# A change to a kernel

A Trainium2 kernel in raw Bass. Each change is traced through the code before it is run; then its result is given, and at the end why.

## The inputs

From the reference program:

~~~python
kernel_name = 'mk_vit_tower_cls_d2_tok_img512_r4_736758'
~~~

The reference program's inputs, by name, type and shape:

~~~text
x: float32 [64, 3, 176, 208]
cls_tok: float32 [1, 1, 128]
L0_tok_W: float32 [128, 768]
L0_tok_b: float32 [128]
L0_tok_cls_token: float32 [1, 1, 128]
L0_tok_pos_emb: float32 [1, 144, 1]
L0_attn_W_phi: float32 [8, 128, 16]
L0_attn_b_phi: float32 [8, 16]
L0_attn_W_e: float32 [8, 16, 16]
L0_attn_b_e: float32 [8, 16]
L0_attn_W_g: float32 [8, 16, 128]
L0_attn_g_bias: float32 [1, 128]
L0_attn_W_psi: float32 [8, 128, 16]
L0_attn_b_psi: float32 [8, 16]
L0_attn_W_h: float32 [8, 16, 128]
L0_attn_h_bias: float32 [1, 128]
L0_ffn_W: float32 [64, 128]
L0_ffn_B_param: float32 [64, 128]
L0_ffn_attn_cos: float32 [64, 128]
L0_ffn_attn_sin: float32 [64, 128]
L0_ffn_proj_cos_w: float32 [128, 64]
L0_ffn_proj_sin_w: float32 [128, 64]
L1_attn_Wq: float32 [128, 64]
L1_attn_bq: float32 [64]
L1_attn_Wk: float32 [128, 64]
L1_attn_bk: float32 [64]
L1_attn_Wv: float32 [128, 128]
L1_attn_bv: float32 [128]
L1_attn_gamma: float32 [128]
L1_attn_beta: float32 [128]
L1_ffn_ln1_g: float32 [128]
L1_ffn_ln1_b: float32 [128]
L1_ffn_Wq: float32 [128, 128]
L1_ffn_bq: float32 [128]
L1_ffn_Wk: float32 [128, 128]
L1_ffn_bk: float32 [128]
L1_ffn_Wv: float32 [128, 128]
L1_ffn_bv: float32 [128]
L1_ffn_Wo: float32 [128, 128]
L1_ffn_bo: float32 [128]
L1_ffn_gate_W: float32 [128, 8]
L1_ffn_gate_b: float32 [8]
L1_ffn_W1: float32 [8, 128, 512]
L1_ffn_b1: float32 [8, 512]
L1_ffn_W2: float32 [8, 512, 128]
L1_ffn_b2: float32 [8, 128]
~~~

## The kernel

This version passes the check below. Parts that the changes do not touch are left out, as marked.

~~~python
from contextlib import ExitStack
import numpy as np
import concourse.bass as bass
from concourse import mybir
ALU = mybir.AluOpType
ACT = mybir.ActivationFunctionType
F32 = mybir.dt.float32
I32 = mybir.dt.int32
I16 = mybir.dt.int16
AX = mybir.AxisListType.X
B, C, IH, IW = 64, 3, 176, 208
PS = 16
PW, PH = IH // PS, IW // PS
NPATCH = PW * PH
N = NPATCH + 2
D = 128
IMGS = 4
CHUNKS = B // IMGS
T = IMGS * N
HALF = T // 2
TT = 116
NT = T // TT
QA = 73
QB = N - QA
QS = ((0, QA), (QA, QB))
H, HD = 8, 16
E, FF = 8, 512
FC = FF // 128
DA = 64
NW = 64
NJ = 4
NI = NW // NJ
LUT = 1024
EPS = 1e-5
MASKED = -1e30
MAGIC = 12582912.0
LR_SCALE = H / (N * D)
TO_LUT = float(np.float32(LUT / (2.0 * np.pi)))
FROM_LUT = float(np.float32(2.0 * np.pi / LUT))
KB = 3
ROW = 2 * D + 2
MT = 256
TOKENS = B * N
REGION = TOKENS + MT
TILES = (TOKENS + E * (MT - 1)) // MT
TILES += -TILES % 4
NOWHERE = 16384
MINUS_PI = -3.1415925
TICKS = 2 * NI
EMB_PE = tuple(f"emb{m}" for m in range(IMGS))
EMB_DVE = ("cls", "emb01", "emb23")
FRONT_PE = ("h0", "x1T", "zg0", "zg1", "cross", "pT", "qT", "attn", "x2T")
FRONT_ACT = ("h0", "x1Ta", "x1Tb", "pT", "qT0", "qT1", "qT2", "qT3", "x2Ta", "x2Tb")
FRONT_DVE = ("bn1", "ln1", "x1", "zg0a", "zg0b", "zg1a", "zg1b", "masked", "wnew", "bnew", "h1", "bn2", "ln2", "x2")
FRONT_POOL = ("eps1", "rstd1", "hb", "eps2", "rstd2", "h1hold")
TRIG_DVE = tuple(f"{s}{g}" for g in range(NI) for s in ("k", "add", "and"))
TRIG_ACT = (*(f"{s}{g}" for g in range(NI) for s in ("cos", "sin")), "csT", "silu")
TRIG_PE = (*(f"{s}{g}" for g in range(NI) for s in ("mmcos", "mmsin")), "proj")
TRIG_POOL = ("h2",)
NORM_DVE = ("bn3", "ln3", "x3")
NORM_POOL = ("eps3", "rstd3", "hb3")
def softmax_steps(name):
    steps = []
    for i in range(IMGS):
        steps += [f"{name}0_{i}", f"{name}1_{i}"] + ([f"pv_{i - 1}"] if i else []) + [f"{name}2_{i}", f"{name}3_{i}"]
    return (*steps, f"pv_{IMGS - 1}")
BACK_PE = ("x3T", "q3", "k3", "s3", "v3a", "v3b", "pTa", "oT", "o3", "x4T", "q4", "k4", "v4",
           *(f"{s}_{r}" for r in range(2 * IMGS) for s in ("s4a", "s4b", "mT")), *softmax_steps("st"), "o4", "onT", "wo")
BACK_ACT = ("x3Ta", "x3Tb", "q3", "k3", "v3a", "v3b", "e3", "pTa", "pTb", "oT", "x4Ta", "x4Tb",
            "q4a", "q4b", "k4a", "k4b", "v4a", "v4b", *softmax_steps("exp"), "onTa", "onTb")
BACK_DVE = ("mask3a", "mask3b", "max3", "sub3", "sum3", "rec3", "p3", "y3",
            "bny", "lny", "zy", "h3", "bn4", "ln4", "x4",
            *(f"s4{h}_{r}" for r in range(2 * IMGS) for h in "ab"), "qm0", "qm1", "rsum", "on")
BACK_POOL = ("epsy", "rstdy", "eps4", "rstd4", "x4b", "kM")
ROUTE_PE = ("tT", "gate", "rank")
ROUTE_ACT = ("tTa", "tTb", "gexp")
ROUTE_DVE = ("y4", "bn5", "ln5", "z5", "t5", "glog", "gmax", "gsub",
             "gsum", "gemax", "grec", "gmask", "gscore", "gsmax", "goh", "gw",
             "slots", "slot", "pos", "index", "token", "next", "run")
ROUTE_POOL = ("eps5", "rstd5")
def value(steps, name, chunk):
    return chunk * len(steps) + steps.index(name) + 1
def need(engine, sem, steps, name, chunk):
    v = value(steps, name, chunk)
    if not isinstance(v, int) or v > 0:
        engine.wait_ge(sem, v)
def vit_tower(nc, x, cls_tok, tok_W, tok_b, tok_cls, tok_pos, W_phi, b_phi, W_e, b_e, W_g, g_bias, W_psi, b_psi,
              W_h, h_bias, ffn_W, ffn_B, ffn_cos, ffn_sin, pcos, psin, Wq3, bq3, Wk3, bk3, Wv3, bv3, gamma3, beta3,
              ln_g, ln_b, Wq4, bq4, Wk4, bk4, Wv4, bv4, Wo4, bo4, gate_W, gate_b, W1, b1, W2, b2, out, expert_rows,
              b1_cols):
    with ExitStack() as ctx:
        def sb(name, shape, dt=F32):
            return ctx.enter_context(nc.sbuf_tensor(name, shape, dt))
        def sem(name):
            return ctx.enter_context(nc.semaphore(name))
# ... lines 96 to 135 left out
        gate_row = sb("gate_row", [128, E])
        b1c = sb("b1c", [128, E, FC])
        before = sb("before", [TT, 128])
        patches = sb("patches", [2 * C * PS, 2, PW, IW])
        h0T = sb("h0T", [D, IMGS, N])
        h0_tok = sb("h0_tok", [TT, NT, D])
        hb_tok = h0_tok
        x1_room = sb("x1_room", [128, NT * D])
        x1_tok = x1_room[0:TT].rearrange("p (t d) -> p t d", t=NT)
        x1T = h0T[:, :, :].rearrange("d i n -> d (i n)")
        zg = sb("zg", [QA, 2, IMGS, 256])
        wnew = sb("wnew", [128, IMGS, 128])
        bnew = sb("bnew", [128, IMGS])
        pT = sb("pT", [128, T])
        tT = pT
        qT = x1T
        h1_tok = sb("h1_tok", [TT, NT, D])
        h1_hold = sb("h1_hold", [TT, NT, D])
        x2T = sb("x2T", [D, T])
        kbuf = sb("kbuf", [D, KB, 2, NJ, T], I16)
        trig_buf = sb("trig_buf", [D, 2, 2, NJ, T])
        trig = trig_buf[:, 0]
# ... lines 158 to 162 left out
        hid = sb("hid", [128, H * T])
        hidf = hid[:, :]
        q3T, k3T, oT, pTa = (hidf[0:n, T * i:T * i + T] for i, n in enumerate((128, 128, D, QA)))
        pTb = hidf[0:QB, 4 * T:4 * T + IMGS * QB]
        v3 = hidf[0:QA, 5 * T:5 * T + 2 * IMGS * D].rearrange("p (a i d) -> p a i d", a=2, i=IMGS)
        kM = hidf.rearrange("p (h k) -> p h k", h=H)
        q4T = sb("q4T", [128, 2, T])
        onT = q4T[:, 0]
        k4T = sb("k4T", [128, 2, T])
        o4T = k4T
        s3 = sb("s3", [QA, 2, IMGS, N])
        e3 = hidf[0:QA, 0:2 * IMGS * N].rearrange("p (a i k) -> p a i k", a=2, i=IMGS)
        p4 = [trig[0:QA, b].rearrange("p j k -> p (j k)").rearrange("p (t g j k) -> p t g j k", t=2, g=2, j=NJ)
              for b in range(2)]
        xT = sb("xT", [D, T])
        m3 = sb("m3", [QA, 2 * IMGS])
        sum3 = sb("sum3", [QA, 2 * IMGS])
        rec3 = sb("rec3", [QA, 2 * IMGS])
        y_tok = sb("y_tok", [TT, NT, D])
        z_tok = on_tok = y_tok
# ... lines 183 to 212 left out
        TB = 4
        tailf = [trig_buf[:, k].rearrange("p a j k -> p (a j k)") for k in range(2)]
        def tail(b, at, n):
            return tailf[b // 2][:, at + n * (b % 2):at + n * (b % 2) + n]
        tail_w = [tail(b, 0, 1024) for b in range(TB)]
        tail_rows = [tail(b, 2048, 2 * ROW).rearrange("p (a c) -> p a c", a=2) for b in range(TB)]
        tail_b2 = [tail(b, 3088, D) for b in range(TB)]
        tail_b1 = [tail(b, 3344, FC) for b in range(TB)]
        tail_tT = [tail(b, 3352, MT) for b in range(2)]
        tail_hid = [hidf[:, 1024 * b:1024 * b + 1024].rearrange("p (f k) -> p f k", f=FC) for b in range(2)]
        tail_out = [hidf[:, 2048 + MT * b:2048 + MT * b + MT].rearrange("p (a d) -> p a d", a=2) for b in range(2)]
        tail_ids = sb("tail_ids", [128, 2, 2], I32)
        pad_rows = sb("pad_rows", [128, ROW])
        pad_at = sb("pad_at", [128, 2])
        pad_slot = sb("pad_slot", [128, 2, E])
        pad_index = sb("pad_index", [128, 2, E], I32)
        region = sb("region", [1, E])
        cum = sb("cum", [1, E])
# ... lines 231 to 233 left out
        where = sb("where", [1, 4])
        where_i = sb("where_i", [1, TB, 2], I32)
        psum = ctx.enter_context(nc.psum_tensor("psum", [128, 8, 512], F32))
        acc_ps = psum[:, 0:2, :]
        fr = psum[:, 2:4, :]
        bk = psum[:, 4:8, :]
        fr_tok = fr[0:TT].rearrange("p a b -> p (a b)")[:, 0:NT * D]
        fr_flat = fr.rearrange("p a b -> p (a b)")
        bk_flat = bk.rearrange("p a b -> p (a b)")
        acc_flat = acc_ps.rearrange("p a b -> p (a b)")
        tile_hid_ps = bk[:, 0:2].rearrange("p a (f k) -> p (a f) k", f=2)
        tile_T_ps = [fr[:, b, 0:MT] for b in range(2)]
        tile_mm_ps = [bk[:, 2 + b, 0:MT] for b in range(2)]
        loaded_w = sem("weights_loaded")
        copied_w = sem("patch_weights_copied")
        su_pool = sem("setup_pool")
        su_dve = sem("setup_dve")
        su_pe = sem("setup_pe")
        su_act = sem("setup_act")
        x_loaded = [sem(f"{p}_images_loaded") for p in ("even", "odd")]
        e_pe, e_dve = sem("embed_pe"), sem("embed_dve")
        f_pe, f_act, f_dve, f_pool = sem("front_pe"), sem("front_act"), sem("front_dve"), sem("front_pool")
        t_pe, t_act, t_dve, t_pool = sem("trig_pe"), sem("trig_act"), sem("trig_dve"), sem("trig_pool")
        b_pe, b_act, b_dve, b_pool = sem("back_pe"), sem("back_act"), sem("back_dve"), sem("back_pool")
        n_dve, n_pool = sem("norm_dve"), sem("norm_pool")
        r_pe, r_act, r_dve, r_pool = sem("route_pe"), sem("route_act"), sem("route_dve"), sem("route_pool")
        routed = sem("rows_routed")
        scratch_set = sem("scratch_set")
        padded_at = sem("padding_rows_placed")
        tile_at, tile_loaded = sem("tile_placed"), [sem(f"tile_{b}_loaded") for b in range(TB)]
        tile_T, tile_tT = sem("tile_transposed"), sem("tile_transposed_out")
        tile_hid, tile_gelu, tile_mm = sem("tile_hidden"), sem("tile_gelu"), sem("tile_product")
        tile_ids, tile_done, tile_sum, place = sem("tile_tokens"), sem("tile_done"), sem("tile_sum"), sem("placing")
        stored = sem("stored")
        def row(ap, n=128):
            return ap.unsqueeze(0).to_broadcast([n, *ap.shape])
        W_all = W_g.rearrange("h e w -> (h e) w")
        loads = [
            (tokw_in, tok_W), (addend[:, 2:N], row(tok_pos[0, 1:NPATCH + 1, 0])),
            (su_col[:, 0:1], tok_b.unsqueeze(1)), (su_col[:, 1:2], cls_tok[0, 0].unsqueeze(1)),
# ... lines 274 to 308 left out
        LOADED = 16 * (len(loads) + len(padded))
        ZEROED = 6
        out_rows = out.rearrange("b n d -> (b n) d")
        dve_waited, pool_waited, sp_waited = sem("dve_waited"), sem("pool_waited"), sem("sync_waited")
        def take_waits(engine, waited):
            engine.sem_inc(waited, 1)
        def loads_of_tile(k, b):
            return 80 * (k // TB + 1) if isinstance(k, int) else 80 // TB * (k - b) + 80
        block = ctx.enter_context(nc.Block())
        @block.sync
        def _(sp):
            def load(m, c):
                if m < 2:
                    need(sp, e_pe, EMB_PE, f"emb{m + 2}", c - 1)
                else:
                    need(sp, e_pe, EMB_PE, f"emb{m - 2}", c)
                for q in range(2):
                    for ch in range(C):
                        at = C * PS * q + PS * ch
                        sp.dma_start(patches[at:at + PS, m % 2, :, 0:IW - q],
                                     x[IMGS * c + m, ch, :, q:IW].rearrange("(w r) k -> r w k", r=PS)
                                     ).then_inc(x_loaded[m % 2], 16)
            def body(i):
                for m in range(IMGS):
                    load(m, i + 2)
            load(0, 0)
            load(1, 0)
            with nc.allow_non_contiguous_dma(reason="bias columns, once"):
                for dst, src in loads:
                    sp.dma_start(dst, src).then_inc(loaded_w, 16)
            sp.wait_ge(su_dve, ZEROED)
            for dst, src in padded:
                sp.dma_start(dst, src).then_inc(loaded_w, 16)
            sp.wait_ge(su_act, 2)
            sp.dma_start(patch_w[C * PS:].rearrange("p a d -> p (a d)"), odd_w).then_inc(copied_w, 16)
            load(2, 0)
            load(3, 0)
            for m in range(IMGS):
                load(m, 1)
            with nc.allow_non_contiguous_dma(reason="16 bytes a partition, once"):
                sp.dma_start(b1_cols.rearrange("e p k -> p e k"), b1c[:, :, :]).then_inc(scratch_set, 16)
            sp.wait_ge(su_dve, SU_DVE)
            for a in range(2):
                sp.dma_start(expert_rows[E * REGION + 128 * a:E * REGION + 128 * a + 128],
# ... lines 353 to 355 left out
            with sp.Fori(2, CHUNKS - 2) as i:
                body(i)
            def load_tile(k, b, first):
                if not first:
                    sp.wait_ge(tile_mm, k - TB + 1)
                    take_waits(sp, sp_waited)
                    sp.wait_ge(tile_done, k - TB + 1)
                    take_waits(sp, sp_waited)
                sp.wait_ge(tile_at, k + 1)
                take_waits(sp, sp_waited)
                start = sp.value_load(where_i[0:1, b, 0:1], min_val=0, max_val=E * REGION)
                e = sp.value_load(where_i[0:1, b, 1:2], min_val=0, max_val=E - 1)
                loaded = tile_loaded[b]
                sp.dma_start(tail_rows[b], expert_rows[bass.ds(start, MT)].rearrange("(a p) c -> p a c", a=2)
                             ).then_inc(loaded, 16)
                sp.dma_start(tail_w[b][:, 0:FF], W1[bass.ds(e, 1)].rearrange("e d f -> d (e f)")).then_inc(loaded, 16)
                sp.dma_start(tail_w[b][:, FF:].rearrange("p (k d) -> p k d", k=FC),
                             W2[bass.ds(e, 1)].rearrange("e (k p) d -> p (e k) d", p=128)).then_inc(loaded, 16)
                sp.dma_start(tail_b1[b], b1_cols[bass.ds(e, 1)].rearrange("e p k -> p (e k)")).then_inc(loaded, 16)
                sp.dma_start(tail_b2[b], b2[bass.ds(e, 1)].to_broadcast([128, D])).then_inc(loaded, 16)
            sp.wait_ge(scratch_set, 48)
            sp.wait_ge(routed, 80 * CHUNKS + 16 * 2 * E)
            for b in range(TB):
                load_tile(b, b, True)
            with sp.Fori(1, TILES // TB) as i:
                for b in range(TB):
                    load_tile(TB * i + b, b, False)
            sp.wait_ge(stored, 32 * TILES)
        @block.gpsimd
        def _(pool):
            nc.gpsimd.memset(ident[:, :], 0.0).then_inc(su_pool, 1)
            nc.gpsimd.memset(block_mask[:, :], 1.0).then_inc(su_pool, 1)
            nc.gpsimd.memset(maskA[:, :], 0.0).then_inc(su_pool, 1)
            nc.gpsimd.memset(maskB[:, :], 0.0).then_inc(su_pool, 1)
# ... lines 390 to 399 left out
            for e in range(E):
                nc.gpsimd.memset(run[:, e:e + 1], float(REGION * e)).then_inc(su_pool, 1)
                nc.gpsimd.memset(region[:, e:e + 1], float(REGION * e)).then_inc(su_pool, 1)
            pool.wait_ge(su_pool, 6 + E + 5 + 2 * E)
            nc.gpsimd.affine_select(out=before[:, :], in_=before[:, :], compare_op=ALU.is_gt, fill=0.0, base=0,
                                    pattern=[[1, 128]], channel_multiplier=-1).then_inc(su_pool, 1)
# ... lines 406 to 408 left out
            nc.gpsimd.affine_select(out=bm, in_=bm, compare_op=ALU.is_ge, fill=0.0, base=0,
                                    pattern=[[-HD, H], [0, HD]], channel_multiplier=1).then_inc(su_pool, 1)
            pool.wait_ge(su_pool, 14 + 3 * E)
            nc.gpsimd.affine_select(out=bm, in_=bm, compare_op=ALU.is_ge, fill=0.0, base=HD - 1,
                                    pattern=[[HD, H], [0, HD]], channel_multiplier=-1).then_inc(su_pool, 1)
            nc.gpsimd.affine_select(out=maskA[:, :], in_=maskA[:, :], compare_op=ALU.is_ge, fill=MASKED, base=0,
                                    pattern=[[-1, QA]], channel_multiplier=1).then_inc(su_pool, 1)
            nc.gpsimd.affine_select(out=maskB[:, :], in_=maskB[:, :], compare_op=ALU.is_ge, fill=MASKED, base=QA,
                                    pattern=[[-1, N]], channel_multiplier=1).then_inc(su_pool, 1)
            nc.gpsimd.affine_select(out=head_mask[:, :], in_=head_mask[:, :], compare_op=ALU.is_ge, fill=0.0, base=0,
                                    pattern=[[-32, NJ]], channel_multiplier=1).then_inc(su_pool, 1)
            for g in range(2):
                nc.gpsimd.affine_select(out=head_neg[:, g], in_=head_neg[:, g], compare_op=ALU.not_equal, fill=-1.0,
                                        base=-HD - g, pattern=[[-32, NJ]], channel_multiplier=1).then_inc(su_pool, 1)
            pool.wait_ge(su_pool, 20 + 3 * E)
            nc.gpsimd.affine_select(out=head_mask[:, :], in_=head_mask[:, :], compare_op=ALU.is_ge, fill=0.0,
                                    base=HD - 1, pattern=[[32, NJ]], channel_multiplier=-1).then_inc(su_pool, 1)
            def ln(sem_in, steps_in, name, eps, c, sem_out, steps_out):
                need(pool, sem_in, steps_in, "ln" + name, c)
                take_waits(pool, pool_waited)
                nc.gpsimd.tensor_scalar(ve[name][:, :], mv[name][:, :, 1], EPS, 1.0, ALU.add,
                                        ALU.mult).then_inc(sem_out, 1)
                need(pool, sem_out, steps_out, "eps" + name, c)
                nc.gpsimd.tensor_tensor(rstd[name][:, :], ve[name][:, :], minus_half[:, :],
                                        ALU.pow).then_inc(sem_out, 1)
            def front(tick, c):
                if tick == 5:
                    ln(f_dve, FRONT_DVE, "1", EPS, c, f_pool, FRONT_POOL)
                if tick == 8:
                    need(pool, f_act, FRONT_ACT, "h0", c)
                    need(pool, f_dve, FRONT_DVE, "x1", c)
                    nc.gpsimd.tensor_tensor(hb_tok[:, :, :], h0_tok[:, :, :],
                                            hbias_row[0:TT].unsqueeze(1).to_broadcast([TT, NT, D]),
                                            ALU.add).then_inc(f_pool, 1)
                if tick == 13:
                    ln(f_dve, FRONT_DVE, "2", EPS, c, f_pool, FRONT_POOL)
            def hold(c):
                need(pool, f_dve, FRONT_DVE, "ln2", c)
                need(pool, t_pool, TRIG_POOL, "h2", c - 1)
                take_waits(pool, pool_waited)
                nc.gpsimd.tensor_copy(h1_hold[:, :, :], h1_tok[:, :, :]).then_inc(f_pool, 1)
            def trig_end(c):
                need(pool, t_act, TRIG_ACT, "silu", c)
                need(pool, f_pool, FRONT_POOL, "h1hold", c)
                nc.gpsimd.tensor_tensor(h2_tok[:, :, :], h1_hold[:, :, :], silu_tok[:, :, :],
                                        ALU.add).then_inc(t_pool, 1)
            def back(tick, c):
# ... lines 456 to 469 left out
                if tick == 18:
                    need(pool, b_act, BACK_ACT, "k4b", c)
                    take_waits(pool, pool_waited)
                    for h in range(H):
                        g, j = h // NJ, h % NJ
# ... lines 475 to 477 left out
            def route(tick, c):
                if tick == 9:
                    need(pool, r_dve, ROUTE_DVE, "run", c)
                    take_waits(pool, pool_waited)
                    for t in range(NT):
                        nc.gpsimd.indirect_dma_start(
                            out=expert_rows, out_offset=bass.IndirectOffsetOnAxis(ap=row_index[:, t:t + 1], axis=0),
                            in_=rows[:, t], in_offset=None).then_inc(routed, 16)
            pool.wait_ge(loaded_w, LOADED)
            pool.wait_ge(su_dve, SU_DVE)
            def body(i, fronts=True, trigs=True, backs=True, routes=True):
                for tick in range(TICKS):
                    if routes:
                        route(tick, i - 2)
                    if backs:
                        back(tick, i - 1)
                    if fronts:
                        front(tick, i + 1)
                if trigs:
                    trig_end(i)
                    ln(n_dve, NORM_DVE, "3", EPS, i, n_pool, NORM_POOL)
                if fronts:
                    hold(i + 1)
                if backs:
                    ln(r_dve, ROUTE_DVE, "5", EPS, i - 1, r_pool, ROUTE_POOL)
# ... lines 503 to 510 left out
            body(CHUNKS + 1, fronts=False, trigs=False, backs=False)
            pool.wait_ge(padded_at, 1)
            for a in range(2):
                for e in range(E):
# ... lines 515 to 517 left out
            def store_tile(k, b):
                pool.wait_ge(tile_done, k + 1)
                take_waits(pool, pool_waited)
                for a in range(2):
                    nc.gpsimd.indirect_dma_start(
                        out=out_rows, out_offset=bass.IndirectOffsetOnAxis(ap=tail_ids[:, b, a:a + 1], axis=0),
                        in_=tail_out[b][:, a], in_offset=None, bounds_check=TOKENS - 1,
                        oob_is_err=False).then_inc(stored, 16)
            with pool.Fori(0, TILES // 2) as i:
                for b in range(2):
                    store_tile(2 * i + b, b)
        @block.vector
        def _(dve):
            v = nc.vector
            v.memset(bd_we[:, :], 0.0).then_inc(su_dve, 1)
            v.memset(bq4c[:, :], 0.0).then_inc(su_dve, 1)
            v.memset(bk4c[:, :], 0.0).then_inc(su_dve, 1)
# ... lines 535 to 591 left out
            def stats(src, name, c, sem_d, steps):
                for t in range(NT):
                    i = v.bn_stats(bn[name][:, t], src[:, t])
                i.then_inc(sem_d, 1)
                need(dve, sem_d, steps, "bn" + name, c)
                take_waits(dve, dve_waited)
                for t in range(NT):
                    i = v.bn_aggr(mv[name][:, t], bn[name][:, t])
                i.then_inc(sem_d, 1)
            def normal(src, name, c, sem_d, steps, sem_p, steps_p, dst):
                need(dve, sem_d, steps, "ln" + name, c)
                need(dve, sem_p, steps_p, "rstd" + name, c)
                for t in range(NT):
                    i = v.tensor_scalar(dst[:, t], src[:, t], mv[name][:, t, 0:1], rstd[name][:, t:t + 1],
                                        ALU.subtract, ALU.mult)
                i.then_inc(sem_d, 1)
            def embed_out(c):
                need(dve, f_pe, FRONT_PE, "attn", c - 1)
                v.tensor_copy(h0T[:, :, 0:2], addend[:, 0:2].unsqueeze(1).to_broadcast([D, IMGS, 2])).then_inc(e_dve, 1)
                for k in range(2):
                    need(dve, e_pe, EMB_PE, f"emb{2 * k + 1}", c)
                    v.tensor_tensor(h0T[:, 2 * k:2 * k + 2, 2:N],
                                    fr[:, k, 0:2 * NPATCH].rearrange("d (p n) -> d p n", p=2),
                                    addend[:, 2:N].unsqueeze(1).to_broadcast([D, 2, NPATCH]),
                                    ALU.add).then_inc(e_dve, 1)
# ... lines 617 to 661 left out
            def trig_wrap(c, g):
                b = g % KB
                need(dve, t_dve, TRIG_DVE, f"k{g}", c)
                v.tensor_scalar(kbuf[:, b, 0], kbuf[:, b, 1], float(LUT // 4), None, ALU.add).then_inc(t_dve, 1)
                need(dve, t_dve, TRIG_DVE, f"add{g}", c)
                v.tensor_scalar(kbuf[:, b], kbuf[:, b], LUT - 1, None, ALU.bitwise_and).then_inc(t_dve, 1)
            def back(tick, c):
                s3v = s3[:, :, :, :].rearrange("p a i k -> p (a i) k")
                e3v = e3[:, :, :, :].rearrange("p a i k -> p (a i) k")
                if tick == 3:
                    need(dve, b_pe, BACK_PE, "s3", c)
                    v.tensor_tensor(s3[:, 0, :, 0:QA], bk[0:QA, 0, 0:IMGS * QA].rearrange("p (i k) -> p i k", i=IMGS),
                                    maskA[:, :].unsqueeze(1).to_broadcast([QA, IMGS, QA]), ALU.add).then_inc(b_dve, 1)
                    v.tensor_tensor(s3[0:QB, 1].rearrange("p (a i) k -> p a i k", a=2),
                                    bk[0:QB, 1:3, 0:HALF].rearrange("p a (i k) -> p a i k", i=2),
# ... lines 677 to 731 left out
            def softmax_end(c):
                need(dve, b_pe, BACK_PE, "o4", c)
                o4 = bk_flat[0:TT, 0:2 * NT * 128].rearrange("p (h k) -> p h k", k=32)
                v.reciprocal(r4[:, :], o4[:, :, HD]).then_inc(b_dve, 1)
                need(dve, b_dve, BACK_DVE, "rsum", c)
                v.tensor_tensor(on_tok[:, :, :].rearrange("p t (h k) -> p (t h) k", k=HD), o4[:, :, 0:HD],
                                r4[:, :].unsqueeze(2).to_broadcast([TT, NT * H, HD]), ALU.mult).then_inc(b_dve, 1)
            def norm_stats(c):
                need(dve, t_pool, TRIG_POOL, "h2", c)
                stats(h2_tok, "3", c, n_dve, NORM_DVE)
            def norm_out(c):
                need(dve, r_dve, ROUTE_DVE, "y4", c - 1)
                normal(h2_tok, "3", c, n_dve, NORM_DVE, n_pool, NORM_POOL, x3_tok)
            def y4_stats(c):
                need(dve, b_pe, BACK_PE, "wo", c)
                need(dve, b_pool, BACK_POOL, "x4b", c)
                v.tensor_tensor(y_tok[:, :, :].rearrange("p t d -> p (t d)"), bk_flat[0:TT, 1024:1024 + NT * D],
                                x4b_tok[:, :, :].rearrange("p t d -> p (t d)"), ALU.add).then_inc(r_dve, 1)
                need(dve, r_dve, ROUTE_DVE, "y4", c)
                stats(y_tok, "5", c, r_dve, ROUTE_DVE)
                need(dve, r_dve, ROUTE_DVE, "ln5", c)
                for t in range(NT):
                    i = v.scalar_tensor_tensor(out=z_tok[:, t], in0=y_tok[:, t], scalar=mv["5"][:, t, 0:1],
                                               in1=g5_row[0:TT], op0=ALU.subtract, op1=ALU.mult)
                i.then_inc(r_dve, 1)
            def t_out(c):
                need(dve, r_dve, ROUTE_DVE, "z5", c)
                need(dve, r_pool, ROUTE_POOL, "rstd5", c)
                for t in range(NT):
                    i = v.scalar_tensor_tensor(out=t_tok[:, t], in0=z_tok[:, t], scalar=rstd["5"][:, t:t + 1],
                                               in1=b5_row[0:TT], op0=ALU.mult, op1=ALU.add)
                i.then_inc(r_dve, 1)
            def route(tick, c):
                gmax, gsum, gemax, grec, gsmax = (gs[:, i] for i in range(5))
                def over(a):
                    return a.unsqueeze(2).to_broadcast([TT, NT, E])
# ... lines 768 to 804 left out
            def need_routed(eng, c):
                if not isinstance(c, int) or c > 0:
                    eng.wait_ge(routed, 80 * c)
            dve.wait_ge(su_dve, SU_DVE)
            def body(i, embeds=True, fronts=True, trigs=True, backs=True, routes=True):
                for tick in range(TICKS):
                    if routes:
                        route(tick, i - 2)
                    if backs:
                        back(tick, i - 1)
                    if fronts:
                        front(tick, i + 1)
                    if trigs and 2 <= tick < 2 * (NI - KB) + 2:
                        if tick % 2 == 0:
                            trig_steps(i, tick // 2 - 1 + KB)
                        else:
                            trig_wrap(i, tick // 2 - 1 + KB)
                for g in range(KB):
                    if fronts:
                        trig_steps(i + 1, g)
                        trig_wrap(i + 1, g)
                    if trigs and g == 0:
                        norm_stats(i)
                if backs:
                    softmax_end(i - 1)
                    y4_stats(i - 1)
                if trigs:
                    norm_out(i)
                if backs:
                    t_out(i - 1)
                if embeds:
                    embed_out(i + 2)
# ... lines 837 to 853 left out
            v.tensor_copy(pad_index[:, :, :], pad_slot[:, :, :]).then_inc(padded_at, 1)
            v.tensor_scalar(cum[:, :], cum[:, :], 1.0 / MT, (MT - 0.5) / MT - 0.5, ALU.mult, ALU.add).then_inc(place, 1)
            dve.wait_ge(place, 5)
            v.tensor_scalar(cum[:, :], cum[:, :], MAGIC, None, ALU.add).then_inc(place, 1)
# ... lines 858 to 862 left out
            def place_tile(k, b):
                at = 6 + E + PLACE * k
                dve.wait_ge(place, at)
                v.tensor_scalar(tile_no[:, :], tile_no[:, :], 1.0, None, ALU.add).then_inc(place, 1)
                dve.wait_ge(place, at + 1)
                v.tensor_scalar(past[:, :], cum[:, :], tile_no[:, 0:1], None, ALU.is_le).then_inc(place, 1)
                dve.wait_ge(place, at + 2)
                v.tensor_reduce(where[:, 0:1], past[:, :], AX, ALU.add).then_inc(place, 1)
                v.tensor_tensor(past_cum[:, :], past[:, :], cum[:, :], ALU.mult).then_inc(place, 1)
                dve.wait_ge(place, at + 4)
                v.tensor_reduce(where[:, 1:2], past_cum[:, :], AX, ALU.max).then_inc(place, 1)
                v.tensor_scalar(where[:, 3:4], where[:, 0:1], float(E - 1), None, ALU.min).then_inc(place, 1)
                dve.wait_ge(place, at + 6)
                v.tensor_tensor(where[:, 1:2], tile_no[:, :], where[:, 1:2], ALU.subtract).then_inc(place, 1)
                v.tensor_scalar(where[:, 2:3], where[:, 0:1], float(REGION), None, ALU.mult).then_inc(place, 1)
                dve.wait_ge(place, at + 8)
                v.scalar_tensor_tensor(out=where[:, 2:3], in0=where[:, 1:2], scalar=float(MT), in1=where[:, 2:3],
                                       op0=ALU.mult, op1=ALU.add).then_inc(place, 1)
                dve.wait_ge(place, at + 9)
                v.tensor_scalar(where_i[:, b, :], where[:, 2:4], float(E * REGION), None, ALU.min).then_inc(tile_at, 1)
                v.memset(past_cum[:, 0:1], 0.0).then_inc(place, 1)
            def tile_in(k, b, first):
                dve.wait_ge(tile_T, k + 1)
                if not first:
                    dve.wait_ge(tile_mm, k - 1)
                v.tensor_copy(tail_tT[b % 2], tile_T_ps[b % 2]).then_inc(tile_tT, 1)
                if not first:
                    dve.wait_ge(stored, 32 * (k - 1))
                v.tensor_copy(tail_ids[:, b % 2], tail_rows[b][:, :, 2 * D + 1]).then_inc(tile_ids, 1)
            def tile_end(k, b):
                dve.wait_ge(tile_mm, k + 1)
                out_b = tail_out[b % 2]
                v.tensor_tensor(out_b, tile_mm_ps[b % 2].rearrange("p (a d) -> p a d", a=2),
                                tail_b2[b].unsqueeze(1).to_broadcast([128, 2, D]), ALU.add).then_inc(tile_sum, 1)
                dve.wait_ge(tile_sum, k + 1)
                dve.wait_ge(tile_ids, k + 1)
                for a in range(2):
                    i = v.scalar_tensor_tensor(out=out_b[:, a], in0=out_b[:, a],
                                               scalar=tail_rows[b][:, a, 2 * D:2 * D + 1],
                                               in1=tail_rows[b][:, a, D:2 * D], op0=ALU.mult, op1=ALU.add)
                i.then_inc(tile_done, 1)
            def tile(k, b):
                tile_in(k, b, isinstance(k, int) and k < 2)
                if not isinstance(k, int) or k > 0:
                    tile_end(k - 1, (b - 1) % TB)
                dve.wait_ge(tile_loaded[b], loads_of_tile(k, b))
                place_tile(k + TB, b)
            for b in range(TB):
                place_tile(b, b)
            for b in range(TB):
                tile(b, b)
            with dve.Fori(1, TILES // TB) as i:
                for b in range(TB):
                    tile(TB * i + b, b)
            tile_end(TILES - 1, TB - 1)
        @block.scalar
        def _(act):
            a = nc.scalar
            act.wait_ge(su_pe, 1)
            pw = bk_flat[0:C * PS, 0:PS * D].rearrange("p (a q d) -> p a q d", q=2, d=D)
            a.activation(patch_w[0:C * PS], pw[:, :, 0], ACT.Copy).then_inc(su_act, 1)
            a.activation(odd_w.rearrange("p (a d) -> p a d", d=D), pw[:, :, 1], ACT.Copy).then_inc(su_act, 1)
            def evict_T(dst, flat, s):
                a.activation(dst[:, 0:4 * TT], flat[:, 0:4 * TT], ACT.Copy).then_inc(s, 1)
                a.activation(dst[:, 4 * TT:T], flat[:, 512:512 + TT], ACT.Copy).then_inc(s, 1)
            def halves(dst):
                return dst.rearrange("p (a k) -> p a k", a=2)
# ... lines 930 to 951 left out
            def trig_step(tick, c):
                g, cs = tick // 2, tick % 2
                s = ("mmcos", "mmsin")[cs]
                need(act, t_dve, TRIG_DVE, f"and{g}", c)
                if g >= 2:
                    need(act, t_pe, TRIG_PE, f"{s}{g - 2}", c)
                else:
                    need(act, t_pe, TRIG_PE, f"{s}{NI - 2 + g}", c - 1)
                    need(act, b_pe, BACK_PE, f"pv_{IMGS - 1}", c - 2)
                a.activation(trig_buf[:, g % 2, cs], kbuf[:, g % KB, cs], ACT.Sin, bias=MINUS_PI,
                             scale=FROM_LUT).then_inc(t_act, 1)
            def trig_end(c):
                need(act, t_pe, TRIG_PE, f"mmsin{NI - 1}", c)
                a.activation(halves(csT[:, :]), acc_ps[:, :, 0:HALF], ACT.Copy).then_inc(t_act, 1)
                need(act, t_pe, TRIG_PE, "proj", c)
                need(act, b_dve, BACK_DVE, "h3", c - 1)
                a.activation(silu_tok[:, :, :].rearrange("p t d -> p (t d)"), acc_flat[0:TT, 0:NT * D],
                             ACT.Silu).then_inc(t_act, 1)
            def back(tick, c):
# ... lines 971 to 978 left out
                if tick == 3:
                    need(act, b_pe, BACK_PE, "v3a", c)
                    a.activation(v3[:, 0].rearrange("p i d -> p (i d)"), bk[0:QA, 3, :], ACT.Copy).then_inc(b_act, 1)
                if tick == 4:
                    need(act, b_pe, BACK_PE, "v3b", c)
# ... lines 984 to 988 left out
                if tick == 9:
                    need(act, b_pe, BACK_PE, "pTa", c)
                    a.activation(halves(pTa), bk[0:QA, 0:2, 0:HALF], ACT.Copy).then_inc(b_act, 1)
                    a.activation(pTb[:, :], bk[0:QB, 2, 0:IMGS * QB], ACT.Copy).then_inc(b_act, 1)
                if tick == 10:
# ... lines 994 to 1013 left out
            def pv_out(i, c):
                need(act, b_pe, BACK_PE, f"pv_{i}", c)
                a.activation(o4T[:, :, N * i:N * i + N], acc_ps[:, i % 2, 0:2 * N].rearrange("p (g k) -> p g k", g=2),
                             ACT.Copy).then_inc(b_act, 1)
# ... lines 1018 to 1032 left out
            def route(tick, c):
                if tick == 5:
                    need(act, r_pe, ROUTE_PE, "tT", c)
                    evict_T(tT, bk_flat, r_act)
                if tick == 7:
                    need(act, r_dve, ROUTE_DVE, "gsub", c)
                    a.activation(ge[:, :, :], gl[:, :, :], ACT.Exp).then_inc(r_act, 1)
            act.wait_ge(loaded_w, LOADED)
            act.wait_ge(su_dve, SU_DVE)
            def body(i, fronts=True, trigs=True, backs=True, routes=True):
                for tick in range(TICKS):
                    if trigs:
                        trig_step(tick, i)
                    if backs:
                        back(tick, i - 1)
                    if routes:
                        route(tick, i - 2)
                    if fronts:
                        front(tick, i + 1)
                if trigs:
                    trig_end(i)
                if backs:
                    back_end(i - 1)
# ... lines 1056 to 1058 left out
            body(2)
            with act.Fori(3, CHUNKS - 1) as i:
                body(i)
            body(CHUNKS - 1, fronts=False)
            body(CHUNKS, fronts=False, trigs=False)
            body(CHUNKS + 1, fronts=False, trigs=False, backs=False)
            def gelu(k, b, first):
                if not first:
                    act.wait_ge(tile_mm, k - 1)
                for f in range(FC):
                    if f % 2 == 0:
                        act.wait_ge(tile_hid, 2 * k + f // 2 + 1)
                    a.activation(tail_hid[b % 2][:, f], tile_hid_ps[:, f], ACT.Gelu_apprx_tanh,
                                 bias=tail_b1[b][:, f:f + 1]).then_inc(tile_gelu, 1)
            for b in range(TB):
                gelu(b, b, b < 2)
            with act.Fori(1, TILES // TB) as i:
                for b in range(TB):
                    gelu(TB * i + b, b, False)
        @block.tensor
        def _(pe):
# ... lines 1080 to 1102 left out
            def transposed(src, flat):
                for t in range(NT):
                    at = TT * t if t < 4 else 512
                    i = tr(flat[:, at:at + TT], src[:, t], ident[0:TT, 0:TT])
                return i
            def tokens(src, flat):
                for t in range(NT):
                    i = tr(flat[0:TT, D * t:D * t + D], src[:, TT * t:TT * t + TT], ident[:, :])
                return i
            def embed(m, c):
                if m == 0:
                    need(pe, f_act, FRONT_ACT, "x2Tb", c - 1)
                pe.wait_ge(x_loaded[m % 2], 96 * (2 * c + m // 2 + 1))
                for k in range(PS // 2):
                    i = mm(fr[:, m // 2, NPATCH * (m % 2):NPATCH * (m % 2) + NPATCH], patch_w[:, k],
                           patches[:, m % 2, :, 2 * k:IW - 1:PS], start=(k == 0), stop=(k == PS // 2 - 1))
                i.then_inc(e_pe, 1)
# ... lines 1120 to 1182 left out
            def trig_end(c):
                need(pe, t_act, TRIG_ACT, "csT", c)
                for t in range(NT):
                    i = mm(acc_flat[0:TT, D * t:D * t + D], csT[:, TT * t:TT * t + TT], proj_w[:, :], start=True, stop=True)
                i.then_inc(t_pe, 1)
# ... lines 1188 to 1273 left out
            def scores(r, i, c):
                t, g = r // 2, r % 2
                k0, n = QS[t]
                at = N * i
                if i or t:
                    need(pe, b_act, BACK_ACT, f"exp{r - 2}_{i}" if t else f"exp{r + 2}_{i - 1}", c)
                else:
                    need(pe, b_dve, BACK_DVE, "qm1", c)
                for j in range(NJ):
                    k = mm(bk[0:n, 2 * g + j // 2, N * (j % 2):N * (j % 2) + N], kM[:, NJ * g + j, at + k0:at + k0 + n],
                           q4T[:, g, at:at + N], start=True, stop=True)
                k.then_inc(b_pe, 1)
            def weighted(i, c, trig_c):
                need(pe, b_act, BACK_ACT, f"exp3_{i}", c)
                if i >= 2:
                    need(pe, b_act, BACK_ACT, f"pv_{i - 2}", c)
                else:
                    need(pe, t_act, TRIG_ACT, "silu", trig_c)
                for g in range(2):
                    for t, (_, n) in enumerate(QS):
                        for j in range(NJ):
                            last = mm(acc_ps[32 * j:32 * j + 32, i % 2, N * g:N * g + N], v4[0:n, t, i, NJ * g + j],
                                      p4[i % 2][0:n, t, g, j], start=(t == 0), stop=(t == 1))
                last.then_inc(b_pe, 1)
# ... lines 1298 to 1344 left out
            def body(i, embeds=True, fronts=True, trigs=True, backs=True, routes=True):
                for tick in range(TICKS):
                    if backs:
                        back(tick, i - 1)
                    if routes:
                        route(tick, i - 2, i - 1 if backs else i - 2)
                    if fronts:
                        front(tick, i + 1)
                    if trigs:
                        trig_step(tick, i)
                def fill(k):
                    if k == 0 and trigs:
                        trig_end(i)
                    if k and embeds:
                        embed(k - 1, i + 2)
                if backs:
                    back_end(i - 1, i if trigs else i - 1, fill)
                else:
                    for k in range(IMGS + 1):
                        fill(k)
# ... lines 1365 to 1369 left out
            body(2)
            with pe.Fori(3, CHUNKS - 2) as i:
                body(i)
            body(CHUNKS - 2, embeds=False)
            body(CHUNKS - 1, embeds=False, fronts=False)
            body(CHUNKS, embeds=False, fronts=False, trigs=False)
            body(CHUNKS + 1, embeds=False, fronts=False, trigs=False, backs=False)
            def product(k, b):
                pe.wait_ge(tile_gelu, FC * (k + 1))
                for a in range(2):
                    for f in range(FC):
                        i = mm(tile_mm_ps[b % 2][:, D * a:D * a + D], tail_hid[b % 2][:, f, 128 * a:128 * a + 128],
                               tail_w[b][:, FF + D * f:FF + D * f + D], start=(f == 0), stop=(f == FC - 1))
                i.then_inc(tile_mm, 1)
            def tile(k, b):
                pe.wait_ge(tile_loaded[b], loads_of_tile(k, b))
                if not isinstance(k, int) or k >= 2:
                    pe.wait_ge(tile_tT, k - 1)
                for a in range(2):
                    i = tr(tile_T_ps[b % 2][:, 128 * a:128 * a + 128], tail_rows[b][:, a, 0:D], ident[:, :])
                i.then_inc(tile_T, 1)
                if not isinstance(k, int) or k > 0:
                    product(k - 1, (b - 1) % TB)
                pe.wait_ge(tile_tT, k + 1)
                for f in range(FC):
                    i = mm(tile_hid_ps[:, f], tail_w[b][:, 128 * f:128 * f + 128], tail_tT[b % 2], start=True, stop=True)
                    if f % 2:
                        i.then_inc(tile_hid, 1)
            for b in range(TB):
                tile(b, b)
            with pe.Fori(1, TILES // TB) as i:
                for b in range(TB):
                    tile(TB * i + b, b)
            product(TILES - 1, TB - 1)
PLACE = 10
SU_DVE = 46
POOL_SETUP = 21 + 3 * E
_INS = ['x', 'cls_tok', 'L0_tok_W', 'L0_tok_b', 'L0_tok_cls_token', 'L0_tok_pos_emb', 'L0_attn_W_phi', 'L0_attn_b_phi',
        'L0_attn_W_e', 'L0_attn_b_e', 'L0_attn_W_g', 'L0_attn_g_bias', 'L0_attn_W_psi', 'L0_attn_b_psi', 'L0_attn_W_h',
        'L0_attn_h_bias', 'L0_ffn_W', 'L0_ffn_B_param', 'L0_ffn_attn_cos', 'L0_ffn_attn_sin', 'L0_ffn_proj_cos_w',
# ... lines 1410 to 1413 left out
def kernel(**inputs):
# ... lines 1415 to 1420 left out
    for name in _INS:
        a = _np.ascontiguousarray(inputs[name])
        arrays[f"in_{name}_dram"] = a
        args.append(nc.dram_tensor(f"in_{name}_dram", a.shape, _mybir.dt.from_np(a.dtype), kind="ExternalInput").ap())
    args.append(nc.dram_tensor("out_0_dram", (B, N, D), F32, kind="ExternalOutput").ap())
    args.append(nc.dram_tensor("expert_rows", (E * REGION + MT, ROW), F32, kind="Internal").ap())
    args.append(nc.dram_tensor("b1_cols", (E, 128, FC), F32, kind="Internal").ap())
# ... lines 1428 to 1431 left out
~~~

## The check

Each version is built for the chip and then run in the instruction-level simulator with its race detector on. The run must end, and the outputs must be finite and agree with the reference within bounds. A version can fail by a data race, a semaphore race, a deadlock, NaN or inf, wrong values, a read of memory that it has not written, or a refusal by the build. The simulator fills memory that was never written with NaN and refuses most reads of bytes that still belong to an earlier tile.

## Change 1, to the kernel above

~~~diff
--- before.py
+++ after.py
@@ -37,7 +37,7 @@
 LR_SCALE = H / (N * D)
 TO_LUT = float(np.float32(LUT / (2.0 * np.pi)))
 FROM_LUT = float(np.float32(2.0 * np.pi / LUT))
-KB = 3
+KB = 4
 ROW = 2 * D + 2
 MT = 256
 TOKENS = B * N
@@ -143,7 +143,8 @@
         x1_room = sb("x1_room", [128, NT * D])
         x1_tok = x1_room[0:TT].rearrange("p (t d) -> p t d", t=NT)
         x1T = h0T[:, :, :].rearrange("d i n -> d (i n)")
-        zg = sb("zg", [QA, 2, IMGS, 256])
+        qk_room = sb("qk_room", [128, 4 * T])
+        zg = qk_room[0:QA, 0:2 * IMGS * 256].rearrange("p (a i k) -> p a i k", a=2, i=IMGS)
         wnew = sb("wnew", [128, IMGS, 128])
         bnew = sb("bnew", [128, IMGS])
         pT = sb("pT", [128, T])
@@ -166,9 +167,9 @@
         pTb = hidf[0:QB, 4 * T:4 * T + IMGS * QB]
         v3 = hidf[0:QA, 5 * T:5 * T + 2 * IMGS * D].rearrange("p (a i d) -> p a i d", a=2, i=IMGS)
         kM = hidf.rearrange("p (h k) -> p h k", h=H)
-        q4T = sb("q4T", [128, 2, T])
+        q4T = qk_room[:, 0:2 * T].rearrange("p (g k) -> p g k", g=2)
         onT = q4T[:, 0]
-        k4T = sb("k4T", [128, 2, T])
+        k4T = qk_room[:, 2 * T:4 * T].rearrange("p (g k) -> p g k", g=2)
         o4T = k4T
         s3 = sb("s3", [QA, 2, IMGS, N])
         e3 = hidf[0:QA, 0:2 * IMGS * N].rearrange("p (a i k) -> p a i k", a=2, i=IMGS)
@@ -220,8 +221,8 @@
         tail_b1 = [tail(b, 3344, FC) for b in range(TB)]
         tail_tT = [tail(b, 3352, MT) for b in range(2)]
         tail_hid = [hidf[:, 1024 * b:1024 * b + 1024].rearrange("p (f k) -> p f k", f=FC) for b in range(2)]
-        tail_out = [hidf[:, 2048 + MT * b:2048 + MT * b + MT].rearrange("p (a d) -> p a d", a=2) for b in range(2)]
-        tail_ids = sb("tail_ids", [128, 2, 2], I32)
+        tail_out = [hidf[:, 2048 + MT * b:2048 + MT * b + MT].rearrange("p (a d) -> p a d", a=2) for b in range(TB)]
+        tail_ids = sb("tail_ids", [128, TB, 2], I32)
         pad_rows = sb("pad_rows", [128, ROW])
         pad_at = sb("pad_at", [128, 2])
         pad_slot = sb("pad_slot", [128, 2, E])
@@ -241,7 +242,7 @@
         fr_flat = fr.rearrange("p a b -> p (a b)")
         bk_flat = bk.rearrange("p a b -> p (a b)")
         acc_flat = acc_ps.rearrange("p a b -> p (a b)")
-        tile_hid_ps = bk[:, 0:2].rearrange("p a (f k) -> p (a f) k", f=2)
+        tile_hid_ps = [(bk, acc_ps)[f // 2][:, f % 2, 0:MT] for f in range(FC)]
         tile_T_ps = [fr[:, b, 0:MT] for b in range(2)]
         tile_mm_ps = [bk[:, 2 + b, 0:MT] for b in range(2)]
         loaded_w = sem("weights_loaded")
@@ -264,7 +265,7 @@
         tile_T, tile_tT = sem("tile_transposed"), sem("tile_transposed_out")
         tile_hid, tile_gelu, tile_mm = sem("tile_hidden"), sem("tile_gelu"), sem("tile_product")
         tile_ids, tile_done, tile_sum, place = sem("tile_tokens"), sem("tile_done"), sem("tile_sum"), sem("placing")
-        stored = sem("stored")
+        stored = [sem(f"tile_{b}_stored") for b in range(TB)]
         def row(ap, n=128):
             return ap.unsqueeze(0).to_broadcast([n, *ap.shape])
         W_all = W_g.rearrange("h e w -> (h e) w")
@@ -380,7 +381,8 @@
             with sp.Fori(1, TILES // TB) as i:
                 for b in range(TB):
                     load_tile(TB * i + b, b, False)
-            sp.wait_ge(stored, 32 * TILES)
+            for b in range(TB):
+                sp.wait_ge(stored[b], 32 * (TILES // TB))
         @block.gpsimd
         def _(pool):
             nc.gpsimd.memset(ident[:, :], 0.0).then_inc(su_pool, 1)
@@ -522,10 +524,10 @@
                     nc.gpsimd.indirect_dma_start(
                         out=out_rows, out_offset=bass.IndirectOffsetOnAxis(ap=tail_ids[:, b, a:a + 1], axis=0),
                         in_=tail_out[b][:, a], in_offset=None, bounds_check=TOKENS - 1,
-                        oob_is_err=False).then_inc(stored, 16)
-            with pool.Fori(0, TILES // 2) as i:
-                for b in range(2):
-                    store_tile(2 * i + b, b)
+                        oob_is_err=False).then_inc(stored[b], 16)
+            with pool.Fori(0, TILES // TB) as i:
+                for b in range(TB):
+                    store_tile(TB * i + b, b)
         @block.vector
         def _(dve):
             v = nc.vector
@@ -881,17 +883,17 @@
                 dve.wait_ge(place, at + 9)
                 v.tensor_scalar(where_i[:, b, :], where[:, 2:4], float(E * REGION), None, ALU.min).then_inc(tile_at, 1)
                 v.memset(past_cum[:, 0:1], 0.0).then_inc(place, 1)
-            def tile_in(k, b, first):
+            def tile_in(k, b):
                 dve.wait_ge(tile_T, k + 1)
-                if not first:
-                    dve.wait_ge(tile_mm, k - 1)
+                if not isinstance(k, int) or k >= 2:
+                    dve.wait_ge(tile_hid, FC * (k - 1))
                 v.tensor_copy(tail_tT[b % 2], tile_T_ps[b % 2]).then_inc(tile_tT, 1)
-                if not first:
-                    dve.wait_ge(stored, 32 * (k - 1))
-                v.tensor_copy(tail_ids[:, b % 2], tail_rows[b][:, :, 2 * D + 1]).then_inc(tile_ids, 1)
+                if not isinstance(k, int):
+                    dve.wait_ge(stored[b], 32 // TB * (k - b))
+                v.tensor_copy(tail_ids[:, b], tail_rows[b][:, :, 2 * D + 1]).then_inc(tile_ids, 1)
             def tile_end(k, b):
                 dve.wait_ge(tile_mm, k + 1)
-                out_b = tail_out[b % 2]
+                out_b = tail_out[b]
                 v.tensor_tensor(out_b, tile_mm_ps[b % 2].rearrange("p (a d) -> p a d", a=2),
                                 tail_b2[b].unsqueeze(1).to_broadcast([128, 2, D]), ALU.add).then_inc(tile_sum, 1)
                 dve.wait_ge(tile_sum, k + 1)
@@ -902,9 +904,9 @@
                                                in1=tail_rows[b][:, a, D:2 * D], op0=ALU.mult, op1=ALU.add)
                 i.then_inc(tile_done, 1)
             def tile(k, b):
-                tile_in(k, b, isinstance(k, int) and k < 2)
-                if not isinstance(k, int) or k > 0:
-                    tile_end(k - 1, (b - 1) % TB)
+                tile_in(k, b)
+                if not isinstance(k, int) or k >= 2:
+                    tile_end(k - 2, (b - 2) % TB)
                 dve.wait_ge(tile_loaded[b], loads_of_tile(k, b))
                 place_tile(k + TB, b)
             for b in range(TB):
@@ -914,6 +916,7 @@
             with dve.Fori(1, TILES // TB) as i:
                 for b in range(TB):
                     tile(TB * i + b, b)
+            tile_end(TILES - 2, TB - 2)
             tile_end(TILES - 1, TB - 1)
         @block.scalar
         def _(act):
@@ -1066,9 +1069,8 @@
                 if not first:
                     act.wait_ge(tile_mm, k - 1)
                 for f in range(FC):
-                    if f % 2 == 0:
-                        act.wait_ge(tile_hid, 2 * k + f // 2 + 1)
-                    a.activation(tail_hid[b % 2][:, f], tile_hid_ps[:, f], ACT.Gelu_apprx_tanh,
+                    act.wait_ge(tile_hid, FC * k + f + 1)
+                    a.activation(tail_hid[b % 2][:, f], tile_hid_ps[f], ACT.Gelu_apprx_tanh,
                                  bias=tail_b1[b][:, f:f + 1]).then_inc(tile_gelu, 1)
             for b in range(TB):
                 gelu(b, b, b < 2)
@@ -1376,30 +1378,38 @@
             body(CHUNKS + 1, embeds=False, fronts=False, trigs=False, backs=False)
             def product(k, b):
                 pe.wait_ge(tile_gelu, FC * (k + 1))
+                if not isinstance(k, int) or k >= 2:
+                    pe.wait_ge(tile_sum, k - 1)
                 for a in range(2):
                     for f in range(FC):
                         i = mm(tile_mm_ps[b % 2][:, D * a:D * a + D], tail_hid[b % 2][:, f, 128 * a:128 * a + 128],
                                tail_w[b][:, FF + D * f:FF + D * f + D], start=(f == 0), stop=(f == FC - 1))
                 i.then_inc(tile_mm, 1)
+            def hidden(k, b):
+                pe.wait_ge(tile_tT, k + 1)
+                for f in range(FC):
+                    if not isinstance(k, int) or k > 0:
+                        pe.wait_ge(tile_gelu, FC * (k - 1) + f + 1)
+                    mm(tile_hid_ps[f], tail_w[b][:, 128 * f:128 * f + 128], tail_tT[b % 2], start=True,
+                       stop=True).then_inc(tile_hid, 1)
             def tile(k, b):
+                if not isinstance(k, int) or k >= 1:
+                    hidden(k - 1, (b - 1) % TB)
                 pe.wait_ge(tile_loaded[b], loads_of_tile(k, b))
                 if not isinstance(k, int) or k >= 2:
                     pe.wait_ge(tile_tT, k - 1)
                 for a in range(2):
                     i = tr(tile_T_ps[b % 2][:, 128 * a:128 * a + 128], tail_rows[b][:, a, 0:D], ident[:, :])
                 i.then_inc(tile_T, 1)
-                if not isinstance(k, int) or k > 0:
-                    product(k - 1, (b - 1) % TB)
-                pe.wait_ge(tile_tT, k + 1)
-                for f in range(FC):
-                    i = mm(tile_hid_ps[:, f], tail_w[b][:, 128 * f:128 * f + 128], tail_tT[b % 2], start=True, stop=True)
-                    if f % 2:
-                        i.then_inc(tile_hid, 1)
+                if not isinstance(k, int) or k >= 2:
+                    product(k - 2, (b - 2) % TB)
             for b in range(TB):
                 tile(b, b)
             with pe.Fori(1, TILES // TB) as i:
                 for b in range(TB):
                     tile(TB * i + b, b)
+            hidden(TILES - 1, TB - 1)
+            product(TILES - 2, TB - 2)
             product(TILES - 1, TB - 1)
 PLACE = 10
 SU_DVE = 46
~~~

### Trace

1. Hunks in order.
- `KB` 3→4: `kbuf` slots, `g % KB`, the DVE prefetch loop.
- `zg`, `q4T`/`onT` and `k4T`/`o4T` become views of the new `qk_room`.
- `tail_out` and `tail_ids` go from two slots to four.
- `tile_hid_ps` becomes four 256-column pieces: banks 4 and 5 (`bk`), banks 0 and 1 (`acc_ps`).
- `stored` becomes four semaphores; SP's final wait and Pool's loop follow.
- DVE: `tile_in` waits change, `tile_end` lags by two tiles, one more `tile_end` at the end.
- ACT: gelu waits per `f`.
- PE: `hidden` split out, lag one; `product` lags two and waits `tile_sum`.

2. Constants. N=145, T=580, NI=16, TICKS=32, TILES=(9280+2040)//256=44, so 11 groups of four. Per-partition space: `kbuf` grows 2·4·580·2=9280 bytes, `tail_ids` 16. Before, `zg` 8192 plus `q4T` and `k4T` 4640 each; now one room of 9280. Net +1104 bytes. The total cannot be formed, since many allocations are left out; growth is small.

3. `KB`. Does DVE still produce every g? In-body steps run for `2 <= tick < 2 * (NI - KB) + 2` = 26: tick 2 gives g=4, tick 24 gives g=15, wraps at ticks 3 to 25. The previous body's end produced g=0..3. All 16 are made in the order of `TRIG_DVE`, so its counts stand. The slot-reuse wait lies inside `trig_steps`, which is left out. The distance needed is the same kind: g=4 at tick 2 needs slot 0, read by ACT at ticks 0 and 1. Prefetched g=3 of the next chunk reuses slot 3, last read at g=15; ACT reaches that with `and15` made at tick 25, so no cycle arises. `trig_wrap` indexes by `g % KB` and ACT by the same expression.

4. `zg` over q4T/k4T, direction one: can DVE write `zg` of chunk i+2 in body i+1 while chunk i-1 still uses the room? At the end of body i DVE runs `y4_stats(i-1)`, which begins `need(dve, b_pe, BACK_PE, "wo", c)`. `wo` is the last PE step of the back part, after `o4` (reads o4T) and after the onT transposes. The o4T writes by `pv_out` and the onT writes are consumed before it. The `zg` writes follow on DVE in the next body. Closed by that wait.

5. Direction two: can ACT write q4T of chunk i-1 before PE `cross` of chunk i+1 has read `zg`? The exact lines are left out. Printed ticks bound it. Pool runs `ln(..."2"...)` of the front at tick 13, so attn, and before it ACT's `pT` and `qT` steps, belong before that. ACT's `pT` eviction follows PE's `pT`, which follows `cross` in `FRONT_PE`. The back part has pTa at tick 9 and oT at 10, then o3, y3, bny, the y norm, h3, the norm-4 steps and x4T; Pool waits for `k4b` at tick 18. So q4a comes after ACT's front `pT` in ACT order, which carries the order from `cross`. Chunks without a front or back only remove one side. Views are in bounds: zg takes 2048 of 2320 columns; each of q4T and k4T takes 1160.

6. PE tail by hand. tile(0): transposes, tile_T=1. tile(1): `hidden(0)` waits tile_tT≥1, four matmuls, tile_hid=4; transposes, tile_T=2. tile(2): `hidden(1)` waits tile_tT≥2 and gelu≥1,2,3,4; transposes; `product(0)` waits gelu≥4. tile(3): hidden(2), transposes, product(1). tile(4): hidden(3), transposes, product(2) waits tile_sum≥1. Last trip tile(43): hidden(42), transposes, product(41). Afterwards hidden(43,3), product(42,2), product(43,3). All 44 of each occur once.

7. DVE tail. tile(0), tile(1): tile_in, no tile_end. tile(2): tile_in(2) waits tile_hid≥4, i.e. hidden(0) has read `tail_tT[0]`; tile_end(0) waits tile_mm≥1. Generally 4(k-1) increments mean hidden(k-2) is complete, issued in PE tile(k-1), before tile_T for k. After the loop: tile_end(42,2), tile_end(43,3); 42%4=2, 43%4=3.

8. Is there a deadlock? PE tile(k) needs tile_tT≥k (DVE tile_in(k-1)), gelu of k-2, load k, and tile_sum≥k-3 for product(k-2), from tile_end(k-4) in DVE tile(k-2). ACT gelu(k-2) needs tile_mm≥k-3, from product(k-4) in PE tile(k-2). SP load k needs tile_mm and tile_done≥k-3: tile_end(k-4) in DVE tile(k-2), whose input tile_T(k-2) depends only on load k-2. `tile_at`≥k+1 comes from DVE tile(k-4). Every dependency points to an earlier stage. At the end: product(42) needs sum≥41, tile_end(40) in tile(42); product(43) needs 42, tile_end(41) in tile(43). Both are met before DVE reaches its final waits.

9. PSUM. Can PE write a bank ACT is reading? `hidden` waits `FC * (k - 1) + f + 1`, so piece f's earlier gelu is finished, and other pieces sit in other banks. The Trainium skill's PSUM page makes collisions a matter of bank and quadrant; four separate banks satisfy that. Transposes use banks 2 and 3, with DVE reading tile k-2 from the same bank finished by tile_tT≥k-1. Products use 6 and 7; `pe.wait_ge(tile_sum, k - 1)` covers the read of k-2. Dropping the old `tile_mm` wait in tile_in loses nothing: it guarded tail_tT, now guarded by tile_hid.

10. Banks 0 and 1 newly in the tail: who read them last? ACT's `silu` and `pv_out`. `o4` on PE consumes all pv_out results, and `weighted` waits `silu`. hidden(0) comes later in PE order, after tile_loaded, itself behind `routed`. Ordered. Each matmul has start=True, so stale written-bits do not matter.

11. SBUF tail buffers. `tail_hid[b % 2]` for gelu(k) waits tile_mm≥k-1, product(k-2) finished. `tail_out[b]` spans hid columns 2048..3071, clear of tail_hid at 0..2047 and within 4640. It is rewritten by tile_end(k), which follows tile_in(k)'s wait `32 // TB * (k - b)`: k=4 gives 32, k=7 gives 8·4=32, k=43 gives 8·40=320. Each slot's semaphore gains 32 per tile, so 32·i is exactly all previous tiles in that slot. Tiles 0..3 have no predecessor.

12. Can a later store meet that wait? Store k requires tile_done k+1, which follows the wait in DVE order, so no foreign increment counts. This fits the Trainium skill's DMA page: one semaphore per in-flight slot, full count only. SP ends on 32·11=352 per slot, all stores.

13. Input slots: load k overwrites rows last read by tile_end(k-4), guarded by tile_done; the ids copy is covered by `dve.wait_ge(tile_ids, k + 1)` in tile_end. Weights are read by hidden and product, b1 by gelu, all before tile_mm≥k-3. `where_i` reuse still waits on tile_loaded.

14. Legality: gelu reads fp32 PSUM, 256 columns; matmul outputs are 256 columns in one bank; the `(bk, acc_ps)` pieces are ordinary slices. Both users of `tile_hid_ps` index the list.

15. Weighing. No printed line gives a fault. The remaining risk is in unprinted lines: the slot wait in `trig_steps`, exact ticks of zg and q4, and free SBUF for 1104 bytes. The riskiest new access is ACT's q4T write over `zg`, ordered by ACT's earlier front `pT` step; its reverse is closed by the `wo` wait. The forecast is a pass.

Verdict before the run: it passes the check (chance of passing: 84 in 100).

### Result

The version passed the check.

## Why change 1 passed

A near version failed with a semaphore race:

~~~text
SemaphoreRace: DVE (I-4329) waits for semaphore $145 stored >= 32, which can be met by Pool (I-1318) (incremented it to 16), Pool (I-1321) (incremented it to 32) and also by Pool (I-1328) (incremented it to 48), Pool (I-1331) (incremented it to 64): on hardware the wait may pass after either.
~~~

From that version to this one:

~~~diff
--- before.py
+++ after.py
@@ -266,5 +266,5 @@
         tile_hid, tile_gelu, tile_mm = sem("tile_hidden"), sem("tile_gelu"), sem("tile_product")
         tile_ids, tile_done, tile_sum, place = sem("tile_tokens"), sem("tile_done"), sem("tile_sum"), sem("placing")
-        stored = sem("stored")
+        stored = [sem(f"tile_{b}_stored") for b in range(TB)]
         def row(ap, n=128):
             return ap.unsqueeze(0).to_broadcast([n, *ap.shape])
@@ -382,5 +382,6 @@
                 for b in range(TB):
                     load_tile(TB * i + b, b, False)
-            sp.wait_ge(stored, 32 * TILES)
+            for b in range(TB):
+                sp.wait_ge(stored[b], 32 * (TILES // TB))
         @block.gpsimd
         def _(pool):
@@ -524,5 +525,5 @@
                         out=out_rows, out_offset=bass.IndirectOffsetOnAxis(ap=tail_ids[:, b, a:a + 1], axis=0),
                         in_=tail_out[b][:, a], in_offset=None, bounds_check=TOKENS - 1,
-                        oob_is_err=False).then_inc(stored, 16)
+                        oob_is_err=False).then_inc(stored[b], 16)
             with pool.Fori(0, TILES // TB) as i:
                 for b in range(TB):
@@ -889,5 +890,5 @@
                 v.tensor_copy(tail_tT[b % 2], tile_T_ps[b % 2]).then_inc(tile_tT, 1)
                 if not isinstance(k, int):
-                    dve.wait_ge(stored, 32 * (k - TB + 1))
+                    dve.wait_ge(stored[b], 32 // TB * (k - b))
                 v.tensor_copy(tail_ids[:, b], tail_rows[b][:, :, 2 * D + 1]).then_inc(tile_ids, 1)
             def tile_end(k, b):
~~~

The easiest place to break was reuse of the slots `tail_ids[:, b]` and `tail_out[b]` while stores are in flight. The line that keeps it right is `dve.wait_ge(stored[b], 32 // TB * (k - b))`, together with `.then_inc(stored[b], 16)`.

With `tile_end` lagging by two, DVE has run `tile_end(0)` and `tile_end(1)` before `tile_in(4)`, so the stores of tiles 0 and 1 may both be issued. In the near version both raise one `stored`, to 32 and then 64, while DVE waits for `32 * (k - TB + 1)` = 32. The message prints that: `stored >= 32`, with Pool increments to 16, 32, 48 and 64. Tile 1's increments could fill the count while tile 0's slot is still being read.

With one semaphore per slot, only tile 0 can have raised `stored[0]`, and 32 is everything it gives. The kernel before the change could share one semaphore: its `32 * (k - 1)` equalled all stores DVE had released by then.

The deciding rule, that a wait must not be fillable by different unordered increments, comes from the message. The Trainium skill's DMA page says the same: one semaphore per in-flight slot.

On a chip. No chip run of this version is shown, and a pass in the simulator leaves that open.

The trace in hindsight. The forecast was right. Steps 11 and 12 decided it: per slot 32, 32 and 320 for k=4, 7 and 43 recount correctly, and no later store can reach the wait.

Step 8 is false in one clause: "depends only on load k-2". PE `tile(k-2)` first runs `hidden(k-3)`, which waits `tile_tT` ≥ k-2 and `tile_gelu` up to 4(k-3). Those come from earlier tiles, so the absence of a cycle stands.

Steps 3, 4, 5 and 10 rested partly on left-out lines; the order of `q4a` after the front's `pT` in step 5 was inferred from ticks. The pass settles, for the simulator, the doubts about `trig_steps`, the `qk_room` overlay and the 1104 extra bytes.

To carry over. When a pipeline change lets more than one store be in flight, count how many the consumer has released before its wait. If that exceeds the awaited count on a shared semaphore, check that each slot has its own, or that the extra increments are ordered after the counted ones.
